# A change to a kernel

A Trainium2 kernel in Tile. Each change is traced through the code before it is run; then its result is given, and at the end why.

## The inputs

The reference program's inputs, by name, type and shape:

~~~text
x: float32 [4, 1024, 256]
cond_1024: float32 [4, 256]
ctx_1024: float32 [4, 77, 256]
L0_xcond_w_ada: float32 [256, 2304]
L0_xcond_b_ada: float32 [2304]
L0_xcond_w_qkv: float32 [256, 768]
L0_xcond_b_qkv: float32 [768]
L0_xcond_w_so: float32 [256, 256]
L0_xcond_b_so: float32 [256]
L0_xcond_w_q: float32 [256, 256]
L0_xcond_b_q: float32 [256]
L0_xcond_w_kv: float32 [256, 512]
L0_xcond_b_kv: float32 [512]
L0_xcond_w_co: float32 [256, 256]
L0_xcond_b_co: float32 [256]
L0_xcond_w_m1: float32 [256, 2048]
L0_xcond_b_m1: float32 [2048]
L0_xcond_w_m2: float32 [1024, 256]
L0_xcond_b_m2: float32 [256]
L1_xcond_ln_gamma: float32 [256]
L1_xcond_ln_beta: float32 [256]
L1_xcond_Wq: float32 [256, 256]
L1_xcond_Wk: float32 [256, 256]
L1_xcond_Wv: float32 [256, 256]
L1_xcond_router_W: float32 [768, 3]
L1_xcond_router_b: float32 [3]
L1_xcond_e_w1: float32 [3, 768, 512]
L1_xcond_e_b1: float32 [3, 512]
L1_xcond_e_w2: float32 [3, 512, 256]
L1_xcond_e_b2: float32 [3, 256]
L1_xcond_gate_w1: float32 [768, 256]
L1_xcond_gate_b1: float32 [256]
L1_xcond_gate_w2: float32 [256, 256]
L1_xcond_gate_b2: float32 [256]
L1_xcond_out_w: float32 [256, 256]
L1_xcond_out_b: float32 [256]
~~~

## The kernel

This version passes the check below. Parts that the changes do not touch are left out, as marked.

~~~python
from contextlib import ExitStack
import concourse.bass as bass
import concourse.tile as tile
from concourse import mybir
from concourse.masks import make_identity
from concourse._compat import with_exitstack
F16 = mybir.dt.float16
F32 = mybir.dt.float32
AF = mybir.ActivationFunctionType
ALU = mybir.AluOpType
AX = mybir.AxisListType
P = 128
C = 256
B = 4
L = 1024
LC = 77
H = 16
D = 16
V1 = D + 1
HID = 1024
E = 3
RH = 512
NEV = E * RH + C + E
NJ = (E * RH + C) // P
SENT = -3.0e38
MS = 1.0 / 64.0
NG = 8
DBG = None
MARKS = None
AHEAD = {}
# ... lines 31 to 41 stand in the diff
    thread = ["a"]
    class Urgent:
        def __init__(self, engine, name):
            self.engine, self.name = engine, name
        def __getattr__(self, op):
            f = getattr(self.engine, op)
            def issue(*args, **kw):
                ahead = AHEAD.get((thread[0], self.name), 0)
# ... lines 50 to 56 left out
    sp = nc.sync
    PSUM = bass.MemoryType.PSUM
    x_in, cond, ctxt = a["x"], a["cond_1024"], a["ctx_1024"]
    w0 = {k[len("L0_xcond_"):]: v for k, v in a.items() if k.startswith("L0_xcond_")}
    w1 = {k[len("L1_xcond_"):]: v for k, v in a.items() if k.startswith("L1_xcond_")}
    cp = ctx.enter_context(tc.tile_pool(name="cp", bufs=1))
    wp = ctx.enter_context(tc.tile_pool(name="wp", bufs=2))
    dram = ctx.enter_context(tc.tile_pool(name="dram", bufs=2, space=bass.MemoryType.DRAM))
    pp = ctx.enter_context(tc.tile_pool(name="pp", bufs=2, space=PSUM))
    def const(shape, dt, name):
        return cp.tile(shape, dt, tag=name, name=name)
    def mark(label):
        if MARKS is not None:
            MARKS.append((label, len(nc.cur_bb.bb.instructions)))
    uid = [0]
    def work(shape, dt, tag, bufs=None):
        uid[0] += 1
        return wp.tile(shape, dt, tag=tag, name=f"{tag}_{uid[0]}", bufs=bufs)
# ... lines 75 to 88 stand in the diff
        return psum(tag, PSB[tag])
    def kview(w):
        return w.rearrange("(k p) n -> p k n", p=P)
    def mm3(dst, pairs, bias=None):
        seq = []
        for lh, ll, rh, rl in pairs:
            seq += [(lh, rh), (lh, rl), (ll, rh)]
        if bias is not None:
# ... lines 97 to 99 left out
    def mm32(dst, pairs):
        for i, (l, r) in enumerate(pairs):
            pe.matmul(dst, l, r, start=(i == 0), stop=(i == len(pairs) - 1))
    def raw(shape):
        n = 1
        for s in shape[1:]:
            n *= s
        assert n <= 512
        t = work([P, 512], F32, "th", bufs=WB["th"])
        v = t[: shape[0], :n]
        if len(shape) == 3:
            v = v.rearrange("p (a b) -> p a b", a=shape[1])
        elif len(shape) == 4:
            v = v.rearrange("p (a b c) -> p a b c", a=shape[1], b=shape[2])
        return v
    def split(hi, lo, src, scale=1.0):
        act.activation(hi, src, AF.Copy, scale=scale)
        dve.scalar_tensor_tensor(lo, src, scale, hi, op0=ALU.mult, op1=ALU.subtract)
    def load_split(hi, lo, src, scale=1.0):
# ... lines 119 to 121 left out
    id32 = const([P, P], F32, "id32")
    make_identity(nc, id32)
    id16 = const([P, P], F16, "id16")
    dve.tensor_copy(id16, id32)
    mhalf = const([P, 4], F32, "mhalf")
    pool.memset(mhalf, -0.5)
    ones2 = const([2, P], F16, "ones2")
    pool.memset(ones2, 1.0)
    vecs = [
# ... lines 131 to 173 stand in the diff
        for j in range(4):
            which, half = j // 2, j % 2
# ... lines 176 to 189 stand in the diff
            g = work([P, C], F32, f"g{s}", bufs=1)
            sp.dma_start(g, gd[s, b].partition_broadcast(P))
            gate_cache[(s, b)] = g
        return gate_cache[(s, b)]
    def mod_cols(s, b):
        return [(modT[:, s, 1, h, b:b + 1], modT[:, s, 0, h, b:b + 1]) for h in range(2)]
    W = {}
    def weight(name, src, kt, n, step, scale=1.0):
        hi, lo = const([P, kt, n], F16, name + "_h"), const([P, kt, n], F16, name + "_l")
        v = kview(src)
        for i in range(0, n, step):
            load_split(hi[:, :, i:i + step], lo[:, :, i:i + step], v[:, :, i:i + step], scale)
# ... lines 202 to 215 stand in the diff
    kst = const([P, 8, 512], F16, "kst")
    qcs = const([P, 8, 512], F16, "qcs")
    pool.memset(kst, 1.0 / MS)
    NVX = 4
    vxs = []
    for i in range(NVX):
        v = const([P, H * V1 + D], F32, f"vx{i}")
# ... lines 223 to 225 left out
    for i in range(2):
        pc = const([P, NCH * P], F32, f"pc{i}")
        pool.memset(pc[:, HC:], 0.0)
        pcs.append(pc)
    w3s = []
    for i in range(2):
        t3 = const([P, 2, 2 * P], F16, f"w3_{i}")
# ... lines 233 to 262 stand in the diff
        count[name] += 1
        return r
    EV1 = 3 * LC - P + 2
    xt = {}
# ... lines 267 to 276 left out
    def ln_a(th, tiles, eps):
# ... lines 278 to 285 left out
        rs2 = work([P, 2], F32, "rs2" + th, bufs=2)
        pool.tensor_tensor(rs2[:, :n], rs[:, :n], mhalf[:, :n], op=ALU.pow)
        nb = work([P, 2], F32, "nb" + th, bufs=2)
        dve.scalar_tensor_tensor(nb[:, :n], mv[:, :n, 0], -1.0, rs2[:, :n], op0=ALU.mult, op1=ALU.mult)
        r = []
        for i, x in enumerate(tiles):
            xn = work([P, C], F32, "xn" + th, bufs=WB["xn" + th])
# ... lines 293 to 306 stand in the diff
    def hl(hT, sl):
        return [(hT[:, 0, kt, sl], hT[:, 1, kt, sl]) for kt in range(2)]
    def feat_mm(dst, w, c0, hT, sl):
        wh, wl = w
        mm3(dst, [(wh[:, kt, c0:c0 + P], wl[:, kt, c0:c0 + P], hh, hlo) for kt, (hh, hlo) in enumerate(hl(hT, sl))])
    def tok_mm(dst, hls, w, c0, n, bias=None):
# ... lines 313 to 322 stand in the diff
        return f
    def stack(dst, f, parts):
        uid[0] += 1
        fd = dram.tile([2, C, 512], F16, tag="fd", name=f"fd_{uid[0]}", bufs=4)
        for i in range(2):
            sp.dma_start(fd[i].rearrange("(j p) t -> p j t", p=P), f[i])
        for i, which in enumerate(parts):
# ... lines 330 to 337 stand in the diff
        act.activation(dst[:, 0], tv, AF.Copy)
        dve.tensor_sub(dst[:, 1], tv, dst[:, 0])
    def residual(th, x, t, g):
        y = work([P, C], F32, "res" + th, bufs=1)
        dve.tensor_mul(y, t, g)
        pool.tensor_add(x, x, y)
    def self_attention(gr):
# ... lines 345 to 351 stand in the diff
            else:
                sp.dma_start(x[:64], x_in[b, r0:L, :])
                sp.dma_start(x[64:], x_in[b, 0:64, :])
            xt[(gr, w)] = x
# ... lines 356 to 362 stand in the diff
            weight("qkv", w0["w_qkv"], 2, 768, 256)
        kf = fm_split(C, W["qkv"], "b_k", hT)
        stack(kst, kf, (0, 1, 0))
        qf = fm_split(0, W["qkv"], "b_qs", hT)
        stack(qst, qf, (0, 0, 1))
        vx = []
        for i in range(2):
            t = ps_a()
# ... lines 371 to 380 left out
        for w in range(4):
            for j in range(2):
                ts = [ps_s(), ps_s()]
                for i in range(8):
                    p0, s = 64 * (i % 2), 4 * j + i // 2
# ... lines 386 to 411 left out
        g0 = gate(0, b)
        yield
        oes, ons = {}, {}
        for step in range(6):
            if step < 4:
                w = step
                po = ps_a()
                for j in range(2):
                    ts = [ps_s(), ps_s()]
                    for i in range(8):
                        p0, s = 64 * (i % 2), 4 * j + i // 2
# ... lines 423 to 425 left out
                    for k in range(2):
                        pt = work([P, 512], F32, "pt", bufs=WB["pt"])
                        act.activation(pt, ts[k], AF.Exp, scale=0.25)
                        for i in range(4):
                            hd = 8 * j + 2 * i + k
# ... lines 431 to 435 left out
            if 0 <= step - 1 < 4:
                w = step - 1
                oe = oes.pop(w)
                t = ps_t()
                for j in range(4):
                    pe.transpose(t[:, j * P:(j + 1) * P], oe[:, j * P:(j + 1) * P], id32)
                tv = t.rearrange("p (j k i e) -> p j i k e", j=2, k=2, e=32)
                rc = work([P, 2, 4, 2], F32, "rc", bufs=2)
                ons[w] = work([P, C], F32, "on", bufs=WB["on"])
                ov = ons[w].rearrange("p (j i k d) -> p j i k d", j=2, k=2, d=D)
                for j in range(2):
                    dve.reciprocal(rc[:, j], tv[:, j, :, :, D])
                    dve.tensor_tensor(ov[:, j], tv[:, j, :, :, :D],
# ... lines 449 to 455 stand in the diff
                residual("a", X[w], t[:, :C], g0)
                dbg("x1", gr, w, X[w])
            yield
    def cross_attention(gr):
        b = gr // 2
# ... lines 461 to 476 stand in the diff
            bias_row(1, row_of(w0["b_co"]))
        kcs, vcs, g1 = kcs_of(b), vcs_of(b), gate(1, b)
        yield
        pcq, ons = {}, {}
# ... lines 481 to 489 stand in the diff
                              kcs[p0:p0 + 48, s, :], start=True, stop=True)
                sv = sc.rearrange("p (h k n) -> p h k n", k=2, n=LC)
                for k in range(2):
                    act.activation(sv[:, :, k, :], ts[k][:, :4 * LC].rearrange("p (h n) -> p h n", n=LC), AF.Copy)
                ta = work([P, 8, 8], F32, "ta", bufs=2)
                tb = work([P, 8, 8], F32, "tb", bufs=2)
                heads = [sc[:, i * LC:(i + 1) * LC] for i in range(8)]
# ... lines 497 to 507 left out
                act.activation(pc[:, :HC], pc[:, :HC], AF.Exp, scale=0.25)
                dve.scalar_tensor_tensor(pc[:, :HC], sc, SENT, pc[:, :HC], op0=ALU.is_equal, op1=ALU.mult)
                pcq[n] = pc
            if n >= 1:
# ... lines 512 to 650 stand in the diff
            for i in range(0, RH, C):
                r.append((w1["e_w1"][e][:, i:i + C], w1["e_b1"][e][i:i + C], e * RH + i, C))
        r.append((w1["gate_w1"], w1["gate_b1"], E * RH, C))
        r.append((w1["router_W"], w1["router_b"], E * RH + C, E))
        return r
    def l1_weights():
        hi, lo = const([P, 2, NJ * P], F16, "w1_h"), const([P, 2, NJ * P], F16, "w1_l")
        for src, _, c0, n in ev_chunks()[:-1]:
# ... lines 659 to 683 stand in the diff
                mm32(t[:LC, :n], [(vT[kt][:, b * LC:(b + 1) * LC], r[:, kt, :]) for kt in range(2)])
# ... lines 685 to 690 stand in the diff
        ob = work([P, C], F32, "y", bufs=WB["y"])[:1]
        sp.dma_start(ob, w1["out_b"].unsqueeze(0))
        hi, lo = const([P, E, 4, C], F16, "w2_h"), const([P, E, 4, C], F16, "w2_l")
        for e in range(E):
            r = [raw([P, 2, C]) for _ in range(2)]
            for k in range(2):
                sp.dma_start(r[k], kview(w1["e_w2"][e])[:, 2 * k:2 * k + 2, :])
            e2 = [work([P, 512], F32, "c32", bufs=WB["c32"]) for _ in range(2)]
            for h in range(2):
                t = ps_t()
                for k in range(4):
                    pe.transpose(t[:, k * P:(k + 1) * P], r[k // 2][:, k % 2, h * P:(h + 1) * P], id32)
                act.activation(e2[h], t, AF.Copy)
            for k in range(4):
                t = ps_m()
                mm32(t[:, :C], [(e2[h][:, k * P:(k + 1) * P], ow[:, h, :]) for h in range(2)])
                act.activation(hi[:, e, k, :], t[:, :C], AF.Copy, scale=0.25)
                dve.scalar_tensor_tensor(lo[:, e, k, :], t[:, :C], 0.25, hi[:, e, k, :],
# ... lines 709 to 715 stand in the diff
    def down(acc, u, wts, first, last, bias):
        seq = []
        for i in range(2):
            tl = slice(i * P, (i + 1) * P)
            d = acc[:, i * C:(i + 1) * C]
            for k in range(2):
                rh, rl = wts[k]
                seq += [(d, u[:, 0, k, tl], rh), (d, u[:, 0, k, tl], rl), (d, u[:, 1, k, tl], rh)]
        if last:
            seq += [(acc[:, i * C:(i + 1) * C], ones2, bias) for i in range(2)]
        for q, (d, l, r) in enumerate(seq):
            pe.matmul(d, l, r, start=(first and q == 0), stop=(last and q == len(seq) - 1), skip_group_check=True)
    def halves(s32):
        u = work([P, 2, 2, C], F16, "u", bufs=WB["u"])
        sv = s32.rearrange("p (k n) -> p k n", k=2)
        act.activation(u[:, 0], sv, AF.Copy)
        pool.tensor_sub(u[:, 1], sv, u[:, 0])
        return u
# ... lines 734 to 747 stand in the diff
        hT = hM.pop(h)
        acc = ps_acc()
        wh, wl = W["m2"]
        g2 = gate(2, h // 4)
        for jp in range(4):
            c32 = work([P, 512], F32, "c32", bufs=WB["c32"])
            th = work([P, 512], F32, "th", bufs=WB["th"])
# ... lines 755 to 762 left out
                dve.scalar_tensor_tensor(c32[:, sl], t[:, C:], col("b_m1", 8 + j), c32[:, sl],
                                         op0=ALU.add, op1=ALU.mult)
# ... lines 765 to 768 left out
            if jp < 3:
                yield
        for i, x in enumerate(pair(h)):
            residual("t", x, acc[:, i * C:(i + 1) * C], g2)
            dbg("x3", h // 2, 2 * (h % 2) + i, x)
        yield
    brg = const([2, C], F16, "brg")
    def second_setup():
# ... lines 777 to 783 stand in the diff
        sp.dma_start(brg[1:2, :], lo)
    def second_front(h):
        b = h // 4
# ... lines 787 to 793 stand in the diff
        for i in range(2):
            mm3(t[:, i * LC:(i + 1) * LC],
                [(hh, hlo, ab[:, 0, kt, :], ab[:, 1, kt, :])
                 for kt, (hh, hlo) in enumerate(hl(hT, slice(i * P, (i + 1) * P)))])
        tv = t[:, :2 * LC].rearrange("p (i k) -> p i k", i=2)
        mx = work([P, 2], F32, "mx", bufs=2)
        dve.tensor_reduce(mx, tv, AX.X, ALU.max, negate=True)
# ... lines 801 to 810 left out
        for i in range(2):
            dve.tensor_scalar_mul(w3[:, i, 0:LC], ew[:, i, :], ri[:, i:i + 1])
            dve.scalar_tensor_tensor(w3[:, i, 2 * LC:3 * LC], ew[:, i, :], ri[:, i:i + 1], w3[:, i, 0:LC],
                                     op0=ALU.mult, op1=ALU.subtract)
        dve.tensor_copy(w3[:, :, LC:2 * LC], w3[:, :, 0:LC])
        yield
        t = ps_t("t", F16, 1024)
        tv = t[:, :512].rearrange("p (k n) -> p k n", k=2)
# ... lines 819 to 825 stand in the diff
        t = ps_t("t")
        for i in range(2):
            tl = slice(i * P, (i + 1) * P)
            seq = []
            for kt, (hh, hlo) in enumerate(hl(hT, tl)):
                seq += [(hh, rh[:, kt, :]), (hh, rl[:, kt, :]), (hlo, rh[:, kt, :])]
            seq.append((wT[:, 0, tl], ev[:, 0, NJ * P:]))
# ... lines 833 to 835 left out
        tv = t[:, :2 * E].rearrange("p (i e) -> p i e", i=2)
        rm = work([P, 2], F32, "rm", bufs=2)
        dve.tensor_reduce(rm, tv, AX.X, ALU.max, negate=True)
# ... lines 839 to 848 left out
    def second_body(h):
        hT, wT, ev, pr = hL.pop(h)
        X = pair(h)
# ... lines 852 to 854 left out
        for e in range(E + 1):
            acc = ps_acc("al")
            nj = 2 if e < E else 1
            for jp in range(nj):
                t = ps_m("pl")
                for k in range(2):
                    c0 = e * RH + (2 * jp + k) * P
                    cs = slice(c0, c0 + P)
# ... lines 863 to 869 left out
                th = work([P, 512], F32, "th", bufs=WB["th"])
# ... lines 871 to 878 left out
                down(acc, u, wts, jp == 0, jp == nj - 1, brow[:, 3 + e, :] if e < E else brg)
                if jp == 0 and e < E:
                    yield
            for i in range(2):
                d = acc[:, i * C:(i + 1) * C]
                if e == 0:
                    act.activation(ys[i], d, AF.Copy, scale=pr[:, i, 0:1])
# ... lines 886 to 892 stand in the diff
                    if DBG is None:
                        store(h // 2, 2 * (h % 2) + i, ys[i])
            yield
    live, nstep = {}, {}
    NEEDS = {
        ("S", 1): lambda i: [("S", i - 1, 8)],
        ("X", 0): lambda i: [("S", i, 8)],
# ... lines 900 to 906 left out
    def step(kind, i):
        n = NG if kind in "SX" else 2 * NG
        if 0 <= i < n:
            k = nstep.get((kind, i), -1) + 1
            for other, j, least in NEEDS.get((kind, k), lambda i: [])(i):
                assert j < 0 or nstep.get((other, j), -1) >= least, (kind, i, k, other, j, least)
        if not 0 <= i < n:
            return []
        if (kind, i) not in live:
            live[(kind, i)] = STAGE[kind](i)
        nstep[(kind, i)] = nstep.get((kind, i), -1) + 1
        return [(f"{kind}{i}.{nstep[(kind, i)]}", live[(kind, i)])]
    STAGE = {"S": self_attention, "X": cross_attention, "M": ff_body, "L": second_body, "f": ff_front,
# ... lines 920 to 935 stand in the diff
            for c in PLAN_T:
                if c == "f" and h < 0:
# ... lines 938 to 943 stand in the diff
            for i, (label, g) in enumerate(plan):
                steps.append(((i + 0.5) / len(plan), k, label, g))
        steps.sort(key=lambda v: v[:2])
        for _, k, label, g in steps:
            mark(label)
            thread[0] = "at"[k]
            next(g)
# ... lines 951 to 959 left out
def build(nc, inputs):
    import numpy as _np
    arrays, args = {}, {}
    for name in _INS:
        v = _np.ascontiguousarray(inputs[name])
        arrays[f"in_{name}_dram"] = v
        args[name] = nc.dram_tensor(f"in_{name}_dram", v.shape, mybir.dt.from_np(v.dtype), kind="ExternalInput").ap()
# ... lines 967 to 977 left out
~~~

## The check

Each version is built for the chip and then run in the instruction-level simulator with its race detector on. The run must end, and the outputs must be finite and agree with the reference within bounds. A version can fail by a data race, a semaphore race, a deadlock, NaN or inf, wrong values, a read of memory that it has not written, or a refusal by the build. The simulator fills memory that was never written with NaN and refuses most reads of bytes that still belong to an earlier tile. Tile gives a tile its slot at its first write; tiles of one tag take their slots in the order in which the code first writes them, while other ready work may be reordered; a deadlock over slots is found when the kernel is built.

## Change 1, to the kernel above

~~~diff
--- before.py
+++ after.py
@@ -31,11 +31,19 @@
 HTAG = ""
 PLAN_A = "S X S X S X S X S X S X S X S X S X Xn Xn S S Xn Xn".split()
 PLAN_T = "M r M r M r M L L f s L f L s L L L".split()
-WB = {"hA": 1, "fm": 3, "xna": 2, "xnt": 2, "u": 2, "y": 2, "th": 4, "c32": 2, "pt": 2, "oe": 2, "on": 2}
+WB = {"hB": 1, "h32": 2, "oT": 2, "wT": 2, "hC": 2, "sc": 2, "ph": 1, "onx": 1, "tg": 1, "kcs": 2, "vcs": 2, "ab": 2, "x": 14, "hA": 1, "fm": 3, "xna": 2, "xnt": 2, "u": 2, "y": 2, "th": 4, "c32": 2, "pt": 2, "oe": 2, "on": 2}
 TAG = {"pl": "pm", "pf": "pm", "al": "acc"}
-PSB = {"pa": 4, "pm": 2, "acc": 2}
+PSB = {"pa": 3, "px": 2, "pm": 2, "acc": 1}
 NCH = 5
 HC = 8 * LC
+def heads_of(c):
+    return P * c // LC, min((P * c + P - 1) // LC, 7)
+VOFF, NV = [], 0
+for _ in range(2):
+    VOFF.append([])
+    for _c in range(NCH):
+        VOFF[-1].append(NV)
+        NV += (heads_of(_c)[1] - heads_of(_c)[0] + 1) * V1
 @with_exitstack
 def pixart_kernel(ctx: ExitStack, tc: tile.TileContext, a: dict, out: bass.AP):
     nc = tc.nc
@@ -75,14 +83,18 @@
     def psum(tag, bufs, shape=(P, 512), dt=F32):
         uid[0] += 1
         return pp.tile(list(shape), dt, tag=tag, name=f"{tag}_{uid[0]}", bufs=bufs)
-    def ps_a():
-        return psum("pa", PSB["pa"])
+    def ps_a(tag="pa"):
+        tag = TAG.get(tag, tag)
+        return psum(tag, PSB[tag])
+    def ps_x():
+        return ps_a("px")
     ps_s = ps_a
     def ps_m(tag="pm"):
         tag = TAG.get(tag, tag)
         return psum(tag, PSB[tag])
     def ps_t(th="a", dt=F32, n=512):
-        tag = "pa" if th == "a" else TAG.get("pf", "pf")
+        tag = {"a": "pa", "x": "px", "t": "pf"}[th]
+        tag = TAG.get(tag, tag)
         return psum(tag, PSB[tag], (P, n), dt)
     def ps_acc(tag="acc"):
         tag = TAG.get(tag, tag)
@@ -131,43 +143,41 @@
         ("b_ada", w0["b_ada"], 18), ("b_k", w0["b_qkv"][C:2 * C], 2), ("b_qs", w0["b_qkv"][0:C], 2),
         ("b_v", w0["b_qkv"][2 * C:3 * C], 2), ("b_q", w0["b_q"], 2), ("b_kc", w0["b_kv"][0:C], 2),
         ("b_m1", w0["b_m1"], 16), ("gamma", w1["ln_gamma"], 2), ("beta", w1["ln_beta"], 2),
+        ("e_b2", w1["e_b2"].rearrange("e c -> (e c)"), 6),
     ]
-    nvec = sum(v[2] for v in vecs) + 6
-    vrow = raw([nvec, P])
-    at, cols = 0, {}
-    for name, ap, n in vecs:
-        sp.dma_start(vrow[at:at + n, :], ap.rearrange("(n p) -> n p", p=P))
-        cols[name] = at
-        at += n
-    cols["e_b2"] = at
-    sp.dma_start(vrow[at:at + 6, :], w1["e_b2"].rearrange("e (n p) -> (e n) p", p=P))
+    cols, nvec = {}, 0
+    for name, _, n in vecs:
+        cols[name] = nvec
+        nvec += n
     vcol = const([P, nvec], F32, "vcol")
-    t = ps_t()
-    pe.transpose(t[:, :nvec], vrow, id32[:nvec, :nvec])
-    act.activation(vcol, t[:, :nvec], AF.Copy)
     hbm1 = const([P, 8], F32, "hbm1")
-    dve.tensor_scalar_mul(hbm1, vcol[:, cols["b_m1"]:cols["b_m1"] + 8], 0.5)
-    def col(name, i=0):
-        return vcol[:, cols[name] + i:cols[name] + i + 1]
-    condr = raw([B, C])
-    sp.dma_start(condr, cond)
     condT = const([P, 2, B], F32, "condT")
     siluT = const([P, 2, B], F32, "siluT")
-    t = ps_t()
-    for kt in range(2):
-        pe.transpose(t[:, kt * B:(kt + 1) * B], condr[:, kt * P:(kt + 1) * P], id32[:B, :B])
-    tv = t[:, :2 * B].rearrange("p (k b) -> p k b", k=2)
-    act.activation(condT, tv, AF.Copy)
-    act.activation(siluT, tv, AF.Tanh, scale=0.5)
-    dve.scalar_tensor_tensor(siluT, siluT, 1.0, condT, op0=ALU.add, op1=ALU.mult)
-    dve.tensor_scalar_mul(siluT, siluT, 0.5)
     modT = const([P, 3, 2, 2, B], F32, "modT")
     gd = dram.tile([3, B, C], F32, tag="gd", name="gd", bufs=1)
-    for s in range(3):
+    def first_setup():
+        condr = raw([B, C])
+        sp.dma_start(condr, cond)
+        vrow = raw([nvec, P])
+        for name, ap, n in vecs:
+            sp.dma_start(vrow[cols[name]:cols[name] + n, :], ap.rearrange("(n p) -> n p", p=P))
+        t = ps_t()
+        for kt in range(2):
+            pe.transpose(t[:, kt * B:(kt + 1) * B], condr[:, kt * P:(kt + 1) * P], id32[:B, :B])
+        tv = t[:, :2 * B].rearrange("p (k b) -> p k b", k=2)
+        act.activation(condT, tv, AF.Copy)
+        act.activation(siluT, tv, AF.Tanh, scale=0.5)
+        dve.scalar_tensor_tensor(siluT, siluT, 1.0, condT, op0=ALU.add, op1=ALU.mult)
+        dve.tensor_scalar_mul(siluT, siluT, 0.5)
+        t = ps_t()
+        pe.transpose(t[:, :nvec], vrow, id32[:nvec, :nvec])
+        act.activation(vcol, t[:, :nvec], AF.Copy)
+        dve.tensor_scalar_mul(hbm1, vcol[:, cols["b_m1"]:cols["b_m1"] + 8], 0.5)
+    def modulation(s, ps):
         wa = [raw([P, 2, C]) for _ in range(2)]
-        t = ps_a()
         for i in range(2):
             sp.dma_start(wa[i], kview(w0["w_ada"])[:, :, 768 * s + C * i:768 * s + C * (i + 1)])
+        t = ps()
         for j in range(4):
             mm32(t[:, j * B:(j + 1) * B],
                  [(wa[j // 2][:, kt, (j % 2) * P:(j % 2 + 1) * P], siluT[:, kt, :]) for kt in range(2)])
@@ -176,14 +186,17 @@
             dve.tensor_scalar(
                 modT[:, s, which, half, :], t[:, j * B:(j + 1) * B],
                 col("b_ada", 6 * s + j), float(which), op0=ALU.add, op1=ALU.add)
+    def modulation_gate(s, ps):
         wg = raw([P, 2, C])
         sp.dma_start(wg, kview(w0["w_ada"])[:, :, 768 * s + 512:768 * s + 768])
-        t = ps_a()
+        bg = work([P, C], F32, "xnt", bufs=WB["xnt"])
+        sp.dma_start(bg[:B], w0["b_ada"][768 * s + 512:768 * s + 768].partition_broadcast(B))
+        t = ps()
         mm32(t[:B, :C], [(siluT[:, kt, :], wg[:, kt, :]) for kt in range(2)])
-        bg = work([P, C], F32, "resa", bufs=1)
-        sp.dma_start(bg[:B], w0["b_ada"][768 * s + 512:768 * s + 768].partition_broadcast(B))
         dve.tensor_add(bg[:B], t[:B, :C], bg[:B])
         sp.dma_start(gd[s], bg[:B])
+    def col(name, i=0):
+        return vcol[:, cols[name] + i:cols[name] + i + 1]
     gate_cache = {}
     def gate(s, b):
         if (s, b) not in gate_cache:
@@ -202,14 +215,14 @@
         W[name] = (hi, lo)
     brow = const([2, 6, C], F16, "brow")
     def bias_row(i, src_ap, scale=1.0):
-        r = work([P, C], F32, "tg", bufs=1)[:1]
+        r = work([P, C], F32, "tg", bufs=WB["tg"])[:1]
         act.activation(r, src_ap, AF.Copy, scale=scale)
         act.activation(brow[0:1, i, :], r, AF.Copy)
         lo = work([1, C], F16, "brl", bufs=1)
         dve.tensor_sub(lo, r, brow[0:1, i, :])
         sp.dma_start(brow[1:2, i, :], lo)
-    def row_of(ap):
-        r = work([P, C], F32, "resa", bufs=1)[:1]
+    def row_of(ap, tag="resa"):
+        r = work([P, C], F32, tag, bufs=WB.get(tag, 1))[:1]
         sp.dma_start(r, ap.unsqueeze(0))
         return r
     qst = const([P, 8, 512], F16, "qst")
@@ -233,30 +246,33 @@
         pool.memset(t3, 0.0)
         pool.memset(t3[:, :, 3 * LC:3 * LC + 2], 1.0)
         w3s.append(t3)
-    kd = dram.tile([P, 8, B, LC], F16, tag="kd", name="kd", bufs=1)
-    vd = dram.tile([B, P, 2, NCH, 2, 3 * V1], F16, tag="vd", name="vd", bufs=1)
-    ad = dram.tile([B, P, 2, 2, LC], F16, tag="ad", name="ad", bufs=1)
+    N = B * LC
+    kf = dram.tile([2, C, N], F16, tag="kf", name="kf", bufs=1)
+    vd = dram.tile([B, P, NV], F32, tag="vd", name="vd", bufs=1)
+    ad = dram.tile([P, 2, 2, N], F16, tag="ad", name="ad", bufs=1)
     evd = dram.tile([B, 2 * P, NEV], F16, tag="evd", name="evd", bufs=1)
     per = {}
-    def per_batch(name, b, shape, bufs, loads):
+    def per_batch(name, b, shape, bufs, loads, dt=F16):
         if (name, b) not in per:
-            t = work(shape, F16, name, bufs=bufs)
+            t = work(shape, dt, name, bufs=bufs)
             for dst, src in loads(t):
                 sp.dma_start(dst, src)
             per[(name, b)] = t
         return per[(name, b)]
     def kcs_of(b):
-        return per_batch("kcs", b, [P, 8, LC], 2, lambda t: [
-            (t[64 * i:64 * i + 48], kd[64 * i:64 * i + 48, :, b, :]) for i in range(2)])
+        return per_batch("kcs", b, [P, 8, LC], WB["kcs"], lambda t: [
+            (t[64 * a2 + D * i:64 * a2 + D * (i + 1)],
+             kf[which].rearrange("(s a d) n -> a d s n", a=2, d=D)[a2][:, :, b * LC:(b + 1) * LC])
+            for i, which in enumerate((0, 1, 0)) for a2 in range(2)])
     def vcs_of(b):
-        return per_batch("vcs", b, [P, 2, NCH, 2, 3 * V1], 2, lambda t: [(t, vd[b])])
+        return per_batch("vcs", b, [P, NV], WB["vcs"], lambda t: [(t, vd[b])], F32)
     def a_of(b):
-        return per_batch("ab", b, [P, 2, 2, LC], 2, lambda t: [(t, ad[b])])
+        return per_batch("ab", b, [P, 2, 2, LC], WB["ab"], lambda t: [
+            (t.rearrange("p k j n -> p (k j) n"),
+             ad.rearrange("p k j n -> p (k j) n")[:, :, b * LC:(b + 1) * LC])])
     def ev_of(b):
         return per_batch("ev", b, [P, 2, NEV], 1, lambda t: [
             (t[:, 0, :], evd[b, :P, :]), (t[:EV1, 1, :], evd[b, P:P + EV1, :])])
-    def heads_of(c):
-        return P * c // LC, min((P * c + P - 1) // LC, 7)
     count = {"vx": 0, "pc": 0, "w3": 0}
     def rotate(name, lst):
         r = lst[count[name] % len(lst)]
@@ -293,14 +309,14 @@
             pool.tensor_scalar(xn, x, rs2[:, i:i + 1], nb[:, i:i + 1], op0=ALU.mult, op1=ALU.add)
             r.append(xn)
         return r
-    def ln_b(th, xns, ab, hT, off):
-        t = ps_t(th)
+    def ln_b(th, xns, ab, hT, off, ps=None):
+        t = ps_t(ps or th)
         tv = t.rearrange("p (h n) -> p h n", h=2)
         for i, xn in enumerate(xns):
             for h in range(2):
                 pe.transpose(tv[:, h, i * P:(i + 1) * P], xn[:, h * P:(h + 1) * P], id32)
         for h in range(2):
-            h32 = work([P, C], F32, "h32" + th, bufs=2)
+            h32 = work([P, C], F32, "h32" + th, bufs=WB["h32"])
             act.activation(h32, tv[:, h, :], AF.Identity, scale=ab[h][0], bias=ab[h][1])
             dve.tensor_copy(hT[:, 0, h, off:off + C], h32)
             pool.tensor_sub(hT[:, 1, h, off:off + C], h32, hT[:, 0, h, off:off + C])
@@ -313,10 +329,10 @@
         wh, wl = w
         b = None if bias is None else (ones2, brow[:, bias, :])
         mm3(dst, [(hh, hlo, wh[:, kt, c0:c0 + n], wl[:, kt, c0:c0 + n]) for kt, (hh, hlo) in enumerate(hls)], b)
-    def fm_split(c0, w, bias, hT):
+    def fm_split(c0, w, bias, hT, ps=None):
         f = [work([P, 2, 512], F16, "fm", bufs=WB["fm"]) for _ in range(2)]
         for j in range(2):
-            t = ps_a()
+            t = (ps or ps_a)()
             feat_mm(t, w, c0 + j * P, hT, slice(0, 512))
             act.activation(f[0][:, j, :], t, AF.Identity, bias=col(bias, j))
             dve.scalar_tensor_tensor(f[1][:, j, :], t, col(bias, j), f[0][:, j, :], op0=ALU.add, op1=ALU.subtract)
@@ -330,8 +346,8 @@
             for a2 in range(2):
                 p0 = 64 * a2 + D * i
                 sp.dma_start(dst[p0:p0 + D], fd[which].rearrange("(s a d) t -> a d s t", a=2, d=D)[a2])
-    def to_features(o, dst):
-        t = ps_t()
+    def to_features(o, dst, th="a"):
+        t = ps_t(th)
         for h in range(2):
             pe.transpose(t[:, h * P:(h + 1) * P], o[:, h * P:(h + 1) * P], id32)
         tv = t[:, :C].rearrange("p (h n) -> p h n", h=2)
@@ -345,7 +361,7 @@
         b = gr // 2
         t0 = 4 * (gr % 2)
         for w in range(4):
-            x = work([P, C], F32, "x", bufs=14)
+            x = work([P, C], F32, "x", bufs=WB["x"])
             r0 = 64 + P * (t0 + w)
             if r0 + P <= L:
                 sp.dma_start(x, x_in[b, r0:r0 + P, :])
@@ -356,7 +372,7 @@
         X = [xt[(gr, w)] for w in range(4)]
         xns = [ln_a("a", X[2 * i:2 * i + 2], 1e-6) for i in range(2)]
         yield
-        hT = work([P, 2, 2, 512], F16, "hA" + HTAG, bufs=WB["hA"])
+        hT = work([P, 2, 2, 512], F16, "hA", bufs=WB["hA"])
         for i in range(2):
             ln_b("a", xns[i], mod_cols(0, b), hT, i * C)
         if gr == 0:
@@ -449,7 +465,7 @@
                                       rc[:, j].unsqueeze(3).broadcast_to([P, 4, 2, D]), op=ALU.mult)
             if 0 <= step - 2 < 4:
                 w = step - 2
-                oT = work([P, 2, 2, P], F16, "oT", bufs=2)
+                oT = work([P, 2, 2, P], F16, "oT", bufs=WB["oT"])
                 to_features(ons.pop(w), oT)
                 t = ps_a()
                 tok_mm(t[:, :C], hl(oT, slice(0, P)), W["so"], 0, C, bias=0)
@@ -461,16 +477,14 @@
         X = [xt[(gr, w)] for w in range(4)]
         if gr == 0:
             weight("q", w0["w_q"], 2, C, C)
-            cross_setup()
-            ev_setup()
-        hT = work([P, 2, 2, 512], F16, "hA", bufs=WB["hA"])
+        hT = work([P, 2, 2, 512], F16, "hA" + HTAG, bufs=WB["hA"])
         for i in range(2):
             xn = ln_a("a", X[2 * i:2 * i + 2], 1e-6)
             yield
-            ln_b("a", xn, mod_cols(1, b), hT, i * C)
+            ln_b("a", xn, mod_cols(1, b), hT, i * C, "x")
             if i == 0:
                 yield
-        qf = fm_split(0, W["q"], "b_q", hT)
+        qf = fm_split(0, W["q"], "b_q", hT, ps_x)
         stack(qcs, qf, (0, 0, 1))
         if gr == 0:
             weight("co", w0["w_co"], 2, C, C)
@@ -481,9 +495,9 @@
         for n in range(9):
             if n < 8:
                 w, hf = n // 2, n % 2
-                sc = work([P, HC], F32, "sc", bufs=2)
+                sc = work([P, HC], F32, "sc", bufs=WB["sc"])
                 pc = rotate("pc", pcs)
-                ts = [ps_s(), ps_s()]
+                ts = [ps_x(), ps_x()]
                 for i in range(8):
                     p0, s = 64 * (i % 2), 4 * hf + i // 2
                     pe.matmul(ts[i % 2][:, (i // 2) * LC:(i // 2 + 1) * LC], qcs[p0:p0 + 48, s, w * P:(w + 1) * P],
@@ -512,139 +526,124 @@
                 w, hf = (n - 1) // 2, (n - 1) % 2
                 pc = pcq.pop(n - 1)
                 if hf == 0:
-                    ons[w] = work([P, C], F32, "onx", bufs=1)
+                    ons[w] = work([P, C], F32, "onx", bufs=WB["onx"])
                 on = ons[w]
-                ph = work([P, 2, NCH, P], F16, "ph", bufs=1)
+                ph = work([P, NCH, P], F32, "ph", bufs=WB["ph"])
                 for c0, nn in ((0, 4), (4, 1)):
-                    t = ps_t()
+                    t = ps_t("x")
                     for c in range(nn):
                         pe.transpose(t[:, c * P:(c + 1) * P], pc[:, (c0 + c) * P:(c0 + c + 1) * P], id32)
-                    tv = t[:, :nn * P].rearrange("p (c n) -> p c n", c=nn)
-                    act.activation(ph[:, 0, c0:c0 + nn, :], tv, AF.Copy)
-                    dve.tensor_sub(ph[:, 1, c0:c0 + nn, :], tv, ph[:, 0, c0:c0 + nn, :])
-                po = ps_a()
+                    act.activation(ph[:, c0:c0 + nn, :], t[:, :nn * P].rearrange("p (c n) -> p c n", c=nn), AF.Copy)
+                po = ps_x()
                 NO = 8 * V1
                 for c in range(NCH):
                     h0, h1 = heads_of(c)
-                    m = (h1 - h0 + 1) * V1
-                    dst = po[:, h0 * V1:h0 * V1 + m]
-                    rh, rl = vcs[:, hf, c, 0, :m], vcs[:, hf, c, 1, :m]
-                    for i, (l, r) in enumerate([(ph[:, 0, c, :], rh), (ph[:, 0, c, :], rl), (ph[:, 1, c, :], rh)]):
-                        pe.matmul(dst, l, r, start=(c == 0 and i == 0), stop=(c == NCH - 1 and i == 2),
-                                  skip_group_check=True)
+                    pe.matmul(po[:, h0 * V1:(h1 + 1) * V1], ph[:, c, :],
+                              vcs[:, VOFF[hf][c]:VOFF[hf][c] + (h1 - h0 + 1) * V1],
+                              start=(c == 0), stop=(c == NCH - 1), skip_group_check=True)
                 tv = po[:, :NO].rearrange("p (h e) -> p h e", e=V1)
                 rc = work([P, 8], F32, "rcc", bufs=2)
                 dve.reciprocal(rc, tv[:, :, D])
                 dve.tensor_tensor(on[:, hf * P:(hf + 1) * P].rearrange("p (h d) -> p h d", d=D), tv[:, :, :D],
                                   rc.unsqueeze(2).broadcast_to([P, 8, D]), op=ALU.mult)
                 if hf == 1:
-                    oT = work([P, 2, 2, P], F16, "oT", bufs=2)
-                    to_features(on, oT)
-                    t = ps_a()
+                    oT = work([P, 2, 2, P], F16, "oT", bufs=WB["oT"])
+                    to_features(on, oT, "x")
+                    t = ps_x()
                     tok_mm(t[:, :C], hl(oT, slice(0, P)), W["co"], 0, C, bias=1)
                     residual("a", X[w], t[:, :C], g1)
                     dbg("x2", gr, w, X[w])
             yield
-    def cross_setup():
-        ctxT = work([P, 2 * NEV], F16, "ev", bufs=1).bitcast(F32)[:, :2 * B * LC].rearrange(
-            "p (k b n) -> p k b n", k=2, b=B)
+    sA = {}
+    def half_tile():
+        return work([P, 2, 2, C], F16, "u", bufs=WB["u"]).rearrange("p a b c -> p a (b c)")
+    def context_setup():
+        ctxT = work([P, 2 * NEV], F16, "ev", bufs=1).bitcast(F32)[:, :2 * N].rearrange("p (k n) -> p k n", k=2)
         for b in range(B):
             r = raw([LC, C])
             sp.dma_start(r, ctxt[b])
-            t = ps_t()
+            t = ps_t("t")
             for kt in range(2):
                 pe.transpose(t[:, kt * LC:(kt + 1) * LC], r[:, kt * P:(kt + 1) * P], id32[:LC, :LC])
-            act.activation(ctxT[:, :, b, :], t[:, :2 * LC].rearrange("p (k n) -> p k n", k=2), AF.Copy)
+            act.activation(ctxT[:, :, b * LC:(b + 1) * LC], t[:, :2 * LC].rearrange("p (k n) -> p k n", k=2), AF.Copy)
         wk = raw([P, 2, C])
         sp.dma_start(wk, kview(w0["w_kv"])[:, :, 0:C])
-        f = [work([P, 2, 512], F16, "fm", bufs=WB["fm"]) for _ in range(2)]
-        N = B * LC
+        f = [half_tile() for _ in range(2)]
         for j in range(2):
-            t = ps_a()
-            mm32(t[:, :N], [(wk[:, kt, j * P:(j + 1) * P], ctxT[:, kt].rearrange("p b n -> p (b n)"))
-                            for kt in range(2)])
+            t = ps_m()
+            mm32(t[:, :N], [(wk[:, kt, j * P:(j + 1) * P], ctxT[:, kt, :]) for kt in range(2)])
             act.activation(f[0][:, j, :N], t[:, :N], AF.Identity, bias=col("b_kc", j))
             dve.scalar_tensor_tensor(f[1][:, j, :N], t[:, :N], col("b_kc", j), f[0][:, j, :N],
                                      op0=ALU.add, op1=ALU.subtract)
-        for i, which in enumerate((0, 1, 0)):
-            for al in range(8):
-                p0 = 64 * (al % 2) + D * i
-                sp.dma_start(kd[p0:p0 + D, al // 2::4].rearrange("p s b n -> p s (b n)"),
-                             f[which][al * D:(al + 1) * D, :, :N])
-        vz = work([P, HC], F32, "sc", bufs=2).bitcast(F16)[:, :2 * NCH * 6 * V1]
-        pool.memset(vz, 0.0)
-        for b in range(B):
-            sp.dma_start(vd[b].rearrange("p a c k n -> p (a c k n)"), vz)
+        for i in range(2):
+            sp.dma_start(kf[i].rearrange("(j p) n -> p j n", p=P), f[i][:, :, :N])
+        yield
         wv = raw([P, 2, C])
         sp.dma_start(wv, kview(w0["w_kv"])[:, :, C:2 * C])
         bv = raw([LC, C])
         sp.dma_start(bv, w0["b_kv"][C:2 * C].partition_broadcast(LC))
-        vh = [work([P, HC], F32, "sc", bufs=2).bitcast(F16)[:LC, :B * H * V1].rearrange("p (b n) -> p b n", b=B)
-              for _ in range(2)]
-        for k in range(2):
-            pool.memset(vh[k], 1.0 - k)
+        shifted = raw([LC, 2 * P + LC - 2])
+        pool.memset(shifted, 0.0)
+        dve.tensor_copy(shifted[:, P - 1:P - 1 + LC], id32[:LC, :LC])
         for b in range(B):
-            t = ps_a()
-            mm32(t[:LC, :C], [(ctxT[:, kt, b, :], wv[:, kt, :]) for kt in range(2)])
-            v32 = work([P, C], F32, "resa", bufs=1)
-            dve.tensor_add(v32[:LC], t[:LC, :C], bv)
-            vv = v32[:LC].rearrange("p (h d) -> p h d", d=D)
-            dst = [vh[k][:, b, :].rearrange("p (h e) -> p h e", e=V1)[:, :, :D] for k in range(2)]
-            act.activation(dst[0], vv, AF.Copy)
-            dve.tensor_sub(dst[1], vv, dst[0])
-        for hf in range(2):
-            for h in range(8):
+            t = ps_m()
+            mm32(t[:LC, :C], [(ctxT[:, kt, b * LC:(b + 1) * LC], wv[:, kt, :]) for kt in range(2)])
+            v = work([P, 512], F32, "c32", bufs=WB["c32"])[:LC, :H * V1]
+            vv = v.rearrange("p (h e) -> p h e", e=V1)
+            pool.memset(vv[:, :, D:], 1.0)
+            dve.tensor_tensor(vv[:, :, :D], t[:LC, :C].rearrange("p (h d) -> p h d", d=D),
+                              bv.rearrange("p (h d) -> p h d", d=D), op=ALU.add)
+            po = ps_acc()
+            for hf in range(2):
                 for c in range(NCH):
-                    lo, hi = max(h * LC, c * P), min((h + 1) * LC, (c + 1) * P)
-                    if lo < hi:
-                        h0 = heads_of(c)[0]
+                    h0, h1 = heads_of(c)
+                    for h in range(h0, h1 + 1):
+                        o = VOFF[hf][c] + (h - h0) * V1
+                        z = P - 1 - (h * LC - c * P)
                         hd = 8 * hf + h
-                        cs = slice((h - h0) * V1, (h - h0 + 1) * V1)
-                        for k in range(2):
-                            sp.dma_start(vd[:, lo - c * P:hi - c * P, hf, c, k, cs].rearrange("b p n -> p b n"),
-                                         vh[k][lo - h * LC:hi - h * LC, :, hd * V1:(hd + 1) * V1])
-        l1_scores_setup(ctxT)
-    sA = {}
-    def l1_scores_setup(ctxT):
-        N = B * LC
-        ctx2 = [ctxT[:, kt].rearrange("p b n -> p (b n)") for kt in range(2)]
+                        pe.matmul(po[:, o:o + V1], shifted[:, z:z + P], v[:, hd * V1:(hd + 1) * V1],
+                                  start=True, stop=True)
+            vs = work([P, 512], F32, "c32", bufs=WB["c32"])
+            act.activation(vs[:, :NV], po[:, :NV], AF.Copy)
+            sp.dma_start(vd[b], vs[:, :NV])
+            if b == 0 or b == B - 1:
+                yield
         wk = raw([P, 2, C])
         sp.dma_start(wk, kview(w1["Wk"]))
+        wq = raw([P, 2, C])
+        sp.dma_start(wq, kview(w1["Wq"]))
         kTs = [work([P, 512], F32, "c32", bufs=WB["c32"]) for _ in range(2)]
         for j in range(2):
             t = ps_m()
-            mm32(t[:, :N], [(wk[:, kt, j * P:(j + 1) * P], ctx2[kt]) for kt in range(2)])
+            mm32(t[:, :N], [(wk[:, kt, j * P:(j + 1) * P], ctxT[:, kt, :]) for kt in range(2)])
             act.activation(kTs[j][:, :N], t[:, :N], AF.Copy)
-        wq = raw([P, 2, C])
-        sp.dma_start(wq, kview(w1["Wq"]))
         wqT = raw([P, 2, C])
-        t = ps_t()
+        t = ps_t("t")
         for kt in range(2):
             for j in range(2):
                 pe.transpose(t[:, j * C + kt * P:j * C + (kt + 1) * P], wq[:, kt, j * P:(j + 1) * P], id32)
         act.activation(wqT, t.rearrange("p (j n) -> p j n", j=2), AF.Copy)
-        aa = [work([P, 2, 512], F16, "fm", bufs=WB["fm"]) for _ in range(2)]
+        aa = [half_tile() for _ in range(2)]
         for j in range(2):
             t = ps_m()
             mm32(t[:, :N], [(wqT[:, kt, j * P:(j + 1) * P], kTs[kt][:, :N]) for kt in range(2)])
             act.activation(aa[0][:, j, :N], t[:, :N], AF.Copy)
             dve.tensor_sub(aa[1][:, j, :N], t[:, :N], aa[0][:, j, :N])
         for k in range(2):
-            for b in range(B):
-                sp.dma_start(ad[b, :, k], aa[k][:, :, b * LC:(b + 1) * LC])
+            sp.dma_start(ad[:, k], aa[k][:, :, :N])
+        wv = raw([P, 2, C])
+        sp.dma_start(wv, kview(w1["Wv"]))
+        sA["vT"] = []
+        for j in range(2):
+            t = ps_m()
+            mm32(t[:, :N], [(wv[:, kt, j * P:(j + 1) * P], ctxT[:, kt, :]) for kt in range(2)])
+            vt = work([P, 2, 2, C], F16, "hC", bufs=WB["hC"]).rearrange("p a b c -> p (a b c)").bitcast(F32)[:, :N]
+            act.activation(vt, t[:, :N], AF.Copy)
+            sA["vT"].append(vt)
         rh, rl = const([P, 2, E], F16, "r_h"), const([P, 2, E], F16, "r_l")
         load_split(rh, rl, kview(w1["router_W"][0:C]))
         sA["r"] = (rh, rl)
-        wv = raw([P, 2, C])
-        sp.dma_start(wv, kview(w1["Wv"]))
-        vtd = dram.tile([P, 2, N], F32, tag="vtd", name="vtd", bufs=1)
-        for j in range(2):
-            t = ps_m()
-            mm32(t[:, :N], [(wv[:, kt, j * P:(j + 1) * P], ctx2[kt]) for kt in range(2)])
-            vt = work([P, 512], F32, "c32", bufs=WB["c32"])[:, :N]
-            act.activation(vt, t[:, :N], AF.Copy)
-            sp.dma_start(vtd[:, j, :], vt)
-        sA["vT"] = vtd
+        yield
     def ev_chunks():
         r = []
         for e in range(E):
@@ -659,25 +658,22 @@
             load_split(hi[:, :, c0:c0 + n], lo[:, :, c0:c0 + n], kview(src[0:C]))
         W["w1"] = (hi, lo)
     def ev_setup():
-        vT = []
-        for j in range(2):
-            vT.append(work([P, 512], F32, "c32", bufs=WB["c32"]))
-            sp.dma_start(vT[j][:, :B * LC], sA["vT"][:, j, :])
+        vT = sA["vT"]
         for src, bias, c0, n in ev_chunks():
             cs = slice(c0, c0 + n)
             r = raw([P, 2, n])
             sp.dma_start(r, kview(src[2 * C:3 * C]))
-            bb = work([P, C], F32, "resa", bufs=1)[:B]
+            bb = work([P, C], F32, "xnt", bufs=WB["xnt"])[:B]
             sp.dma_start(bb[:, :n], bias.partition_broadcast(B))
             t = ps_m()
             mm32(t[:B, :n], [(condT[:, kt, :], r[:, kt, :]) for kt in range(2)])
             dve.tensor_add(bb[:, :n], t[:B, :n], bb[:, :n])
-            ab = work([P, 2, 512], F16, "fm", bufs=WB["fm"])[:B]
+            ab = work([P, 2, C], F16, "wT", bufs=WB["wT"])[:B]
             split(ab[:, 0, :n], ab[:, 1, :n], bb[:, :n])
             sp.dma_start(evd[:, 3 * LC:3 * LC + 2, cs], ab[:, :, :n])
             r = raw([P, 2, n])
             sp.dma_start(r, kview(src[C:2 * C]))
-            eh, el = [work([P, 2, 512], F16, "fm", bufs=WB["fm"])[:LC].rearrange("p a (c n) -> p (a c) n", n=C)
+            eh, el = [half_tile()[:LC].rearrange("p a (c n) -> p (a c) n", n=C)
                       for _ in range(2)]
             for b in range(B):
                 t = ps_m()
@@ -685,6 +681,7 @@
                 split(eh[:, b, :n], el[:, b, :n], t[:LC, :n])
             for i, e in enumerate((eh, el, eh)):
                 sp.dma_start(evd[:, i * LC:(i + 1) * LC, cs].rearrange("b p n -> p b n"), e[:, :, :n])
+            yield
     def w2_setup():
         ow = raw([P, 2, C])
         sp.dma_start(ow, kview(w1["out_w"]))
@@ -709,7 +706,7 @@
                                          op0=ALU.mult, op1=ALU.subtract)
             t = ps_m()
             mm32(t[:1, :C], [(col("e_b2", 2 * e + h), ow[:, h, :]) for h in range(2)])
-            eb = work([P, C], F32, "xna", bufs=WB["xna"])[:1]
+            eb = work([P, C], F32, "xnt", bufs=WB["xnt"])[:1]
             dve.tensor_add(eb, t[:1, :C], ob)
             bias_row(3 + e, eb, scale=0.5)
         W["w2"] = (hi, lo)
@@ -734,14 +731,14 @@
     def ff_setup():
         weight("m1", w0["w_m1"], 2, 2 * HID, 256)
         weight("m2", w0["w_m2"], 8, C, 64, scale=0.5)
-        bias_row(2, row_of(w0["b_m2"]))
+        bias_row(2, row_of(w0["b_m2"], "xnt"))
     def pair(h):
         return [xt[(h // 2, 2 * (h % 2) + i)] for i in range(2)]
     hM, hL = {}, {}
     def ff_front(h):
         xns = ln_a("t", pair(h), 1e-6)
         yield
-        hM[h] = work([P, 2, 2, C], F16, "hB", bufs=1)
+        hM[h] = work([P, 2, 2, C], F16, "hB", bufs=WB["hB"])
         ln_b("t", xns, mod_cols(2, h // 4), hM[h], 0)
         yield
     def ff_body(h):
@@ -777,7 +774,7 @@
         l1_weights()
         w2_setup()
         weight("g2", w1["gate_w2"], 2, C, C, scale=0.5)
-        rg = row_of(w1["gate_b2"])
+        rg = row_of(w1["gate_b2"], "xnt")
         act.activation(brg[0:1, :], rg, AF.Copy)
         lo = work([1, C], F16, "brl", bufs=1)
         dve.tensor_sub(lo, rg, brg[0:1, :])
@@ -787,7 +784,7 @@
         ab, ev = a_of(b), ev_of(b)
         xns = ln_a("t", pair(h), 1e-5)
         yield
-        hT = work([P, 2, 2, C], F16, "hC", bufs=2)
+        hT = work([P, 2, 2, C], F16, "hC", bufs=WB["hC"])
         ln_b("t", xns, [(col("gamma", i), col("beta", i)) for i in range(2)], hT, 0)
         yield
         t = ps_t("t")
@@ -819,7 +816,7 @@
         for i in range(2):
             for k in range(2):
                 pe.transpose(tv[:, k, i * P:(i + 1) * P], w3[:, i, k * P:(k + 1) * P], id16)
-        wT = work([P, 2, C], F16, "wT", bufs=2)
+        wT = work([P, 2, C], F16, "wT", bufs=WB["wT"])
         act.activation(wT, tv, AF.Copy)
         yield
         rh, rl = sA["r"]
@@ -886,7 +883,7 @@
                 elif e < E:
                     dve.scalar_tensor_tensor(ys[i], d, pr[:, i, e:e + 1], ys[i], op0=ALU.mult, op1=ALU.add)
                 else:
-                    tg = work([P, C], F32, "tg", bufs=1)
+                    tg = work([P, C], F32, "tg", bufs=WB["tg"])
                     act.activation(tg, d, AF.Tanh, scale=0.5)
                     dve.scalar_tensor_tensor(ys[i], tg, 1.0, ys[i], op0=ALU.add, op1=ALU.mult)
                     pool.tensor_add(ys[i], ys[i], X[i])
@@ -920,16 +917,16 @@
              "s": second_front}
     def plan_a(it):
         r = []
-        for c in PLAN_A:
-            r += step(c[0], it - 1 if c == "X" else it)
+        for n, c in enumerate(PLAN_A):
+            if it or n:
+                r += step(c[0], it - 1 if c == "X" else it)
         return r
-    def call(f, *args):
-        f(*args)
-        yield
     def plan_t(it):
         r = []
+        if it == 0:
+            r += setup_plan(0)
         if it == 1:
-            r += [("ms", call(ff_setup)), ("ls", call(second_setup))]
+            r += setup_plan(1)
         for h in (2 * it - 4, 2 * it - 3):
             if h == 0:
                 r += step("f", h) + step("f", h)
@@ -938,6 +935,22 @@
                     continue
                 r += step("s" if c == "r" else c, h - {"M": 0, "L": 1, "f": -1, "s": 0, "r": 1}[c])
         return r
+    def call(f, *args):
+        f(*args)
+        yield
+    ctxs = context_setup()
+    evs = ev_setup()
+    def setup_plan(it):
+        g0, g1, g2, m1, m2 = (call(f, s, ps_m) for f, s in (
+            (modulation_gate, 0), (modulation_gate, 1), (modulation_gate, 2), (modulation, 1), (modulation, 2)))
+        ms, ls = call(ff_setup), call(second_setup)
+        if it == 0:
+            return [("m", g0), ("m", m1), ("C", ctxs), ("C", ctxs), ("m", g1), ("C", ctxs), ("C", ctxs)]
+        return [("m", m2), ("m", g2), ("ms", ms)] + [("e", evs) for _ in ev_chunks()] + [("ls", ls)]
+    step("S", 0)
+    next(live[("S", 0)])
+    first_setup()
+    modulation(0, ps_a)
     for it in range(NG + 3):
         steps = []
         for k, plan in enumerate((plan_a(it), plan_t(it))):
~~~

### Trace

1. The hunks in order.
 - Tables: `WB` gains keys. `PSB` becomes pa 3, px 2, pm 2, acc 1. `heads_of` moves to module level, and `VOFF` and `NV` are added there.
 - PSUM helpers: `ps_a(tag)`, `ps_x`, and `ps_t` with "x".
 - Setup: `first_setup`, `modulation` and `modulation_gate` become functions. `bg` moves from "resa" to "xnt".
 - DRAM: `kd` becomes `kf` [2,C,N], `vd` becomes F32 [B,P,NV], `ad` becomes [P,2,2,N]. The loaders follow.
 - `ln_b`, `fm_split` and `to_features` take a PSUM choice.
 - Cross attention: px tiles, F32 `ph`, F32 `vcs`, one matmul per chunk.
 - `context_setup` and `ev_setup` become generators. `vT` is now kept in "hC", and "u" replaces "fm" for `f`, `aa` and `eh`/`el`.
 - Plans: `setup_plan`, and group 0's first S step is issued early.

2. PSUM space. 3+2+2+1 = 8 tiles of one bank each, and there are 8 banks. "pf" and "pl" map to pm, "al" to acc. `ps_t("t", F16, 1024)` is 2 KiB, one bank. It fits.

3. Can pa with 3 slots lock? In the attention step `po` and two `ts` are live at j=0, so 3. At j=1 two new `ts` need the two slots that the `AF.Exp` activations have read out. The later transpose tile needs one slot once `ts` or `po` has been copied. No printed place holds 4. Lines 386 to 411 and 431 to 435 are left out.

4. px with 2 slots. The two `ts` are copied to `sc`; then come two transpose tiles, each copied to `ph`; then `po`, read by `reciprocal` and `tensor_tensor`; then the `to_features` tile and the projection tile. At most 2 are live.

5. acc with 1 slot. `ff_body` holds `acc` over three yields. PLAN_T runs the four M steps first, with only r between them, and `second_front` uses "pf". The L steps come after. `second_body` takes one `acc` per e and reads it out before the next. In iteration 0 only `context_setup` uses it, one `po` per b. No overlap.

6. Step order in iteration 0. PLAN_A has 11 S, 9 X and 4 Xn. With n=0 skipped and X at -1, 14 remain: S1 to S8 at 0.036 to 0.536, X0 0.607, X1 0.679, S9 0.75, S10 0.821, X2 0.893, X3 0.964. The T side has 7: g0 0.071, m1 0.214, C0 0.357, C1 0.5, g1 0.643, C2 0.786, C3 0.929. `context_setup` yields after `kf`, at b=0, at b=3 and at the end, which is 4, as planned.

7. Is `gd[0]` read before it is written? S has 11 steps. Six belong to the last loop, so `g0 = gate(0, b)` lies in the fifth, S4, at 0.25. g0 at 0.071 writes `gd[0]` first. The `modT` of s=0 is written by `modulation(0, ps_a)` before the main loop, and S1 reads it afterwards.

8. Cross reads. `cross_attention` yields after the first `ln_a`, after `ln_b`, after the second `ln_a`, and after `kcs_of`, `vcs_of` and `gate(1, b)`. So X1 at 0.679 needs m1 (0.214). X3 at 0.964 needs `kf` (C0), `vd[0]` (C1) and `gd[1]` (0.643). All are written earlier. `vd[1..3]` come in C2. X has 4+9 = 13 yields against 13 steps. The assertion for X0 wants S at 8: one step in the prologue plus eight planned gives 8.

9. Iteration 1. h is -2 and -1, so no M, f, s or L step runs. The plan is m2, g2, ms, eight e, ls. `ev_chunks` gives 3·2+1+1 = 8, matching the yields of `ev_setup`. `evd`, `ad`, `sA["r"]` and `W["w1"]` are all written before `second_front(0)` in iteration 2.

10. Does `vT` in "hC" survive? Two tiles fill both slots from C3 to the last e step. The next "hC" writer is `second_front`, in iteration 2. The tile is 1024 F16, thus 512 F32, and N is 308. The "ev" slot with `ctxT` is last read in C3, and `ev_of` comes in iteration 2.

11. Raw slots, 4 of "th". C1 takes `wv`, `bv` and `shifted` and holds them into C2. Between them X0's `weight("q")` takes a raw tile, then g1 takes `wg`. Would `wg` need the slot of `wv`? Slots come from a free pool. `w2_setup` shows the same: `ow` stays live over six raw tiles with 4 slots. So `wg` takes the slot that q's load freed. In C3, `wk`, `wq` and `wqT` are 3; the new `wv` can be fourth, and the router load follows as `wk` frees. The c32 pair `kTs` is live alone, and `v`, `vs` need 2.

12. "u", "xnt", "wT". `f`, `aa` and `eh`/`el` take two "u" tiles at a time, and `halves` starts in iteration 2. "xnt" serves one short-lived tile at a time before any `ln_a("t")`. `eh` as [:77] with (a c), n gives [77,4,256], which is B=4.

13. The value layout. Heads per chunk are 0-1, 1-3, 3-4, 4-6, 6-7: 12 blocks of 17, 204 per half, NV = 408 ≤ 512. `z = P - 1 - (h * LC - c * P)`: c=0,h=0 gives 127; c=1,h=1 gives 127+51 = 178; c=3,h=4 gives 127+76 = 203, ending at 331, exactly the width 2·128+77-2; c=4,h=7 gives 100. `shifted[k, 127+k]` is 1, so value row k lands at p = k + h·77 - c·128 and the other rows are zero. The last used row of chunk 4 is 27+76 = 103, i.e. key column 615, the end of HC.

14. Written bits. Each setup matmul has `start=True, stop=True`. By the Trainium skill's PSUM page that clears bits of the bank but not data, and each of the 408 columns is written once, so the copy to `vs` reads real values. In attention only c=0 starts: c=1 adds onto head 1 and overwrites heads 2 and 3. Every later chunk acts likewise. `ph` and `vcs` are both F32.

15. The key layout. `(s a d)` puts head 2s+a at slot s, row 64a. The score matmul uses a=i%2, s=4hf+i//2, so head 8hf+i. The old writer placed head 8j+al at slot 4j+al//2, row 64(al%2): the same. Rows 48 to 63 are not loaded, and only `p0:p0 + 48` is read. `ad` is [P,k,j,N] on both sides.

16. `hA` has one slot. X writes it in X1 and X3, and of the S steps only S9 and S10 lie between. The next S writes it in its step 1. No crossing. `first_setup` writes `vcol` with nvec = 54 columns, `e_b2` included, before the first `col` call runs.

17. Engines. Pool memsets touch SBUF only, the PSUM reads are by activation or vector, and DMAs touch SBUF or DRAM. The size of `ph` is unchanged at 2560 bytes and `vcs` shrinks from 2040 to 1632, so space does not tighten.

18. Weighing. No fault was found in the printed lines. The riskiest new access is `vcs_of(0)` at X3, closed by the `vd[0]` store in C1, at 0.5. What remains is slot pressure in pa inside lines left out. The forecast is a pass.

Verdict before the run: it passes the check (chance of passing: 86 in 100).

### Result

The version passed the check.

## Why change 1 passed

A near version produced NaN or inf:

~~~text
NonfiniteError: gd_82 has 32768 nan elements, 100%
~~~

From that version to this one (the hunks that bear on the fault; 15 others are left out):

~~~diff
--- before.py
+++ after.py
@@ -946,5 +946,5 @@
         ms, ls = call(ff_setup), call(second_setup)
         if it == 0:
-            return [("m", m1), ("C", ctxs), ("C", ctxs), ("m", g0), ("C", ctxs), ("m", g1), ("C", ctxs)]
+            return [("m", g0), ("m", m1), ("C", ctxs), ("C", ctxs), ("m", g1), ("C", ctxs), ("C", ctxs)]
         return [("m", m2), ("m", g2), ("ms", ms)] + [("e", evs) for _ in ev_chunks()] + [("ls", ls)]
     step("S", 0)
~~~

The most fragile access is the gate load `sp.dma_start(g, gd[s, b].partition_broadcast(P))`, reached from `g0 = gate(0, b)`. The code emits steps sorted by position. S has eleven steps, six of them in the last loop, so `gate(0, 0)` falls in S4, at 3.5/14 = 0.25. The writer of `gd[0]` is `modulation_gate(0, ps_m)`, the entry `g0` of `setup_plan(0)`. Here that entry is first of seven, at 0.5/7 = 0.071, so the store is in the program before the load and Tile orders the two.

In the near version `("m", g0)` stood fourth, at 3.5/7 = 0.5. The load came first in the program, found no earlier write to depend on, and read DRAM that nothing had written. The message fits: 32768 = 128·256 is the broadcast read of one 256-wide row, not the 3072 elements of `gd`. It names `gd_82` but not the pair, so gate 0 is the likely reader. `gate(1, 0)` is not: it falls in X3 at 0.964, after g1 at 0.786 there.

The deciding rule comes from the code and the check: Tile tracks accesses in traced order, so the writer must be traced before the reader. The 15 other differing hunks are not printed; the hunk shown is the one that moves this write.

On a chip. No chip run of this version is shown, and a pass in the simulator leaves that open.

The trace in hindsight. The forecast was right. Step 7 decided it: it placed `gate(0, b)` in S4 at 0.25 and the write at 0.071, which is exactly the order the near version broke. Step 18 ranked `vcs_of(0)` as the riskiest access instead, although step 7 had already closed the real one. The positions, the 12 blocks and 408 columns, the shifts 127, 178, 203 and 100, nvec 54 and the byte counts recount correctly. Step 3 left lines 386 to 411 and 431 to 435 open. Step 11's raw tile for `weight("q")` rests on the left-out body of `load_split`. The pass settles that neither pa nor "th" deadlocks.

To carry over. When setup work is turned into plan entries interleaved with its consumers, compute the sorted position of each DRAM writer and of its first reader, since the tracer cannot order a read after a write that it has not yet seen.
